# A change to a kernel

A Trainium2 kernel in raw Bass. Each change is traced through the code before it is run; then its result is given, and at the end why.

## The inputs

From the reference program:

~~~python
kernel_name = 'mk_recurrent_d1_jaxref_r8_1e2448'
~~~

The reference program's inputs, by name, type and shape:

~~~text
L0_attn_hidden_states: float32 [2, 512, 512]
L0_attn_in_proj_w: float32 [18560, 512]
L0_attn_conv_w: float32 [10240, 1, 4]
L0_attn_conv_b: float32 [10240]
L0_attn_dt_bias: float32 [128]
L0_attn_D: float32 [128]
L0_attn_norm_w: float32 [8192]
L0_attn_out_proj_w: float32 [512, 8192]
L0_ffn_w1: int32 [5504, 64]
L0_ffn_s1: float32 [11008]
L0_ffn_w2: int32 [5504, 64]
L0_ffn_s2: float32 [11008]
L0_ffn_w3: int32 [5504, 64]
L0_ffn_s3: float32 [11008]
~~~

## The kernel

This version passes the check below. Parts that the changes do not touch are left out, as marked.

~~~python
from contextlib import ExitStack
import concourse.bass as bass
from concourse import mybir
ALU = mybir.AluOpType
ACT = mybir.ActivationFunctionType
F32 = mybir.dt.float32
R32 = mybir.dt.float32r
I32 = mybir.dt.int32
P = 128
SEQS, SEQ, DIM = 2, 512, 512
KT = DIM // P
HEADS, HD = 128, 64
GROUPS, CHUNK = 8, 128
INTER = HEADS * HD
GCH = INTER // GROUPS
HALF = GCH // 2
GH = HEADS // GROUPS
NC = SEQ // CHUNK
TT = SEQS * SEQ // P
CONVS = GCH // P + 2
TILES = GCH // P
BODIES = SEQS * GROUPS
NQ = 4
Q_DT, Q_DEC, Q_CS, Q_CD = range(NQ)
# ... lines 25 to 29 left out
X_POS = [0, 2, 4, 5, 6, 7, 8, 9]
BC_POS = [1, 3]
class Body:
    def __init__(self, n, seq, group):
        self.n, self.seq, self.group = n, seq, group
    def plus(self, d):
        m = self.seq + d
        if m == self.seq:
            return self
        return Body(self.n + d, m % SEQS, self.group + m // SEQS if m // SEQS else self.group)
    def exists(self):
        return not isinstance(self.n, int) or 0 <= self.n < BODIES
    def is_number(self, n):
        return isinstance(self.n, int) and self.n == n
def at(body, k, d):
    k += d
    return body.plus(k // TILES), k % TILES
def wait(eng, sem, count):
    if isinstance(count, int) and count <= 0:
        return
    eng.wait_ge(sem, count)
FILL, DRAIN = Body(-1, 1, -1), Body(BODIES, 0, GROUPS)
def over_bodies(eng, step, ahead, begin=None):
    for n in range(BODIES):
        for k in range(TILES):
            if n == 0 and begin:
                begin(k)
            step(Body(n, n % SEQS, n // SEQS), k)
            if n == BODIES - 1:
                ahead(k)
    for k in range(3):
        step(DRAIN, k)
def group_exists(group):
    return not isinstance(group, int) or 0 <= group < GROUPS
def gate_piece(body, k):
    if body.seq == 1 and k >= 2:
        group, pos = body.group + 1, k - 2
    elif body.seq == 0 and k < 2:
        group, pos = body.group, k + 6
# ... lines 69 to 74 left out
    nx = body.plus(1)
# ... lines 76 to 78 left out
        pe.matmul(dst, a_hi, b_hi, start=(i == 0), stop=False)
        pe.matmul(dst, a_hi, b_lo, start=False, stop=False)
# ... lines 81 to 87 left out
def build(nc, x, w_conv, w_gate, w_out, w_dt, conv_p, norm_p, head_p, consts, w1q, w1s, w3q, w3s,
# ... lines 89 to 91 left out
    cs_d = nc.dram_tensor("cs_d", (SEQS, HEADS, SEQ), F32).ap()
    e_d = nc.dram_tensor("e_d", (SEQS, HEADS, SEQ), F32).ap()
    hp_d = nc.dram_tensor("hp_d", (SEQS, P, NQ, GROUPS, TILES, 2 * NC), F32).ap()
    mamba_d = nc.dram_tensor("mamba_d", (TT, P, DIM), F32).ap()
    with ExitStack() as ctx:
        def sem(name):
            return ctx.enter_context(nc.semaphore(name))
# ... lines 99 to 101 left out
        mask = alloc(ctx, "mask", [P])
# ... lines 103 to 105 left out
        conv_hi = [alloc(main, f"conv_hi{i}", [KT, P], R32) for i in range(3)]
        conv_lo = [alloc(main, f"conv_lo{i}", [KT, P], R32) for i in range(3)]
        raw_x = alloc(main, "raw_x", [2, DIM])
        raw_b = alloc(main, "raw_b", [DIM])
        raw_g = alloc(main, "raw_g", [DIM])
# ... lines 111 to 114 left out
        gate_hi = [alloc(main, f"gate_hi{h}", [KT, HALF], R32) for h in range(2)]
        gate_lo = [alloc(main, f"gate_lo{h}", [KT, HALF], R32) for h in range(2)]
# ... lines 117 to 120 left out
        gm = alloc(main, "gm", [NC, CHUNK])
        b_tok = alloc(main, "b_tok", [NC, P])
        gate = alloc(main, "gate", [4, SEQ])
        lm = [alloc(main, f"lm{i}", [2 * NC, CHUNK]) for i in range(3)]
        hp = [alloc(main, f"hp{h}", [NQ, TILES, 2 * NC]) for h in range(2)]
# ... lines 126 to 131 left out
        stage = alloc(pre, "stage", [NQ, GROUPS, TILES, 2 * NC])
# ... lines 133 to 174 left out
        bank = [ctx.enter_context(nc.psum_tensor(f"bank{i}", [P, 512], F32)) for i in range(8)]
        ps_a, ps_g, ps_x, ps_y = bank[0:4]
        ps_o = bank[4:8]
        qt_bank = bank[4:8]
# ... lines 179 to 190 left out
        dtp_done = sem("dtp_done")
# ... lines 192 to 194 left out
        pa = sem("pa")
        pd = sem("pd")
        qt_tr = sem("qt_tr")
        qt_ev = sem("qt_ev")
        cs_out = [sem(f"cs_out{b}") for b in range(SEQS)]
        e_out = [sem(f"e_out{b}") for b in range(SEQS)]
        hp0_ev = sem("hp0_ev")
        hp_out = sem("hp_out")
        init_p = sem("init_p")
        rawx_in = [sem(f"rawx_in{i}") for i in range(2)]
        rawb_in = sem("rawb_in")
        rawg_in = sem("rawg_in")
        rawo_in = sem("rawo_in")
        hp_in = [sem(f"hp_in{i}") for i in range(2)]
        row_in = [sem(f"row_in{i}") for i in range(3)]
        ec_in = [sem(f"ec_in{i}") for i in range(2)]
        whi_x, whi_b, whi_g, whi_o = sem("whi_x"), sem("whi_b"), sem("whi_g"), sem("whi_o")
        ws_o = sem("ws_o")
        wlo_x, wlo_b, wlo_g, wlo_o = sem("wlo_x"), sem("wlo_b"), sem("wlo_g"), sem("wlo_o")
        xp_done, bp_done = sem("xp_done"), sem("bp_done")
        tap0_x, tap0_b = sem("tap0_x"), sem("tap0_b")
        taps_x, taps_b = sem("taps_x"), sem("taps_b")
# ... lines 217 to 220 left out
        gm_mm, gm_done = sem("gm_mm"), sem("gm_done")
# ... lines 222 to 225 left out
        min_done, exp_done, sc_done = sem("min_done"), sem("exp_done"), sem("sc_done")
        yd_done, yo_done = sem("yd_done"), sem("yo_done")
# ... lines 228 to 254 left out
        N_SOFT = 3
        N_EXPS = NC + 1
        N_CUM = 4 + NC
        def z_bc(body, i):
            return xt[:, 3, :] if body.n == 0 and i == 1 else z[:, 2, :]
        def wait_hp(eng, body):
            if body.n == 0:
                eng.wait_ge(hp0_ev, NQ)
            else:
                eng.wait_ge(hp_in[body.seq], 16 * (body.group + body.seq))
# ... lines 265 to 268 left out
        def _(sp):
            for t in range(NC):
                sp.dma_start(x_in[:, t, :], x_t[t]).then_inc(x_in_s[t], 16)
# ... lines 272 to 283 stand in the diff
                nx = body.plus(1)
                if k == 3 and nx.exists() and body.exists():
# ... lines 286 to 300 stand in the diff
                        sp.wait_ge(e_out[bd.n], 16)
                    wait(sp, add_done, TILES * bd.n + ke - 1)
                    for j in range(2):
                        sp.dma_start(ec[ke % 2][HD * j:HD * j + HD, :],
                                     e_d[bd.seq, GH * bd.group + 2 * ke + j, CHUNK:SEQ].partition_broadcast(HD)
                                     ).then_inc(ec_in[ke % 2], 16)
                bd, k1 = at(body, k, 1)
                for group, pos in out_piece(bd, k1):
                    wait(sp, wlo_o, TILES * group + pos)
                    sp.dma_start(raw_o[:, :], w_out[group, pos]).then_inc(rawo_in, 16)
                for group, pos in gate_piece(bd, k1):
                    wait(sp, wlo_g, 8 * group + pos)
                    sp.dma_start(raw_g[:, :], w_gate[group, pos]).then_inc(rawg_in, 16)
# ... lines 314 to 326 stand in the diff
                    v = [t[:, :].rearrange("p (k j) -> p k j", k=KT)[:, :, 0:m_rows] for t in (q_raw[i], q_s[i])]
                    sp.dma_start(v[0], wq[:, :, bass.ds(m * P, m_rows)]).then_inc(q_in[i], 16)
# ... lines 329 to 333 left out
            def ahead(s):
# ... lines 335 to 340 left out
            over_bodies(sp, step, ahead)
# ... lines 342 to 363 left out
        def _(pe):
# ... lines 365 to 382 left out
            def conv(body, k):
                bd, kx = at(body, k, 3)
                if bd.exists():
                    m = TILES * bd.n + kx
                    pe.wait_ge(wlo_x, m + 1)
                    wait(pe, taps_x, 3 * m)
                    t = slice(bd.seq * SEQ, (bd.seq + 1) * SEQ)
                    split_mm(pe, ps_a[:, :], [
                        (conv_hi[kx % 2][:, q, :], conv_lo[kx % 2][:, q, :], xn_hi[:, q, t], xn_lo[:, q, t])
                        for q in range(KT)]).then_inc(xp_done, 1)
# ... lines 393 to 409 left out
            def gate_mm(body, k):
                nx = body.plus(1)
                bd, kg = at(body, k, 2)
# ... lines 413 to 431 left out
            def out_mm(body, k):
                n = TILES * body.n + k
                po, ko = at(body, k, -2)
                if po.exists():
# ... lines 436 to 439 left out
                    for c in range(NC):
# ... lines 441 to 444 left out
                        first, last = ko == 0, ko == TILES - 1
# ... lines 446 to 449 left out
            def extra(body, k):
# ... lines 451 to 482 left out
            def turn_x(body, k):
                n = TILES * body.n + k
                bd, k1 = at(body, k, 1)
                if bd.exists():
                    pe.wait_ge(xs_done, TILES * bd.n + k1 + 1)
                    wait(pe, st_done, n + 1)
                    for c in range(NC):
                        mm = pe.transpose(ps_x[:, c * P:(c + 1) * P], xt[:, k1 % 4, c * P:(c + 1) * P], ident[:, :])
                    mm.then_inc(tx_done, 1)
            def step(body, k):
                y_off(body, k)
                conv(body, k)
                y_diag(body, k)
                gate_mm(body, k)
                out_mm(body, k)
                extra(body, k)
                turn_x(body, k)
# ... lines 500 to 505 left out
            def steps_dt(b, dst):
                pe.wait_ge(xnhi_done, NC * (b + 1))
                pe.wait_ge(xnlo_done, NC * (b + 1))
                split_mm(pe, dst[:, :], [
                    (wdt_hi[:, k, :], wdt_lo[:, k, :], xn_hi[:, k, b * SEQ:(b + 1) * SEQ],
                     xn_lo[:, k, b * SEQ:(b + 1) * SEQ]) for k in range(KT)]).then_inc(dtp_done, 1)
            def turn_q(b):
                for q in range(NQ):
                    for c in range(NC):
                        mm = pe.transpose(qt_bank[q][:, c * P:(c + 1) * P], qt[q][:, NC * b + c, :], ident[:, :])
                    mm.then_inc(qt_tr, 1)
            pe.wait_ge(ident_in, 16)
            for t in range(NC):
                turn(t)
# ... lines 520 to 541 stand in the diff
                wait(pe, fm_done, 2 * m - 2 + b)
                mm = split_mm(pe, bank[4 * k + 2 * b + i][0:rows, :], [
                    (up_hi[i][k][:, kk, 0:rows], up_lo[i][k][:, kk, 0:rows], xn_hi[:, kk, t], xn_lo[:, kk, t])
                    for kk in range(KT)])
                if i == last:
                    mm.then_inc(up_done, 1)
            def ahead(s):
                if s == 6:
                    pe.wait_ge(taps_x, 3 * TILES * BODIES)
                    up(0, 0, P, 0, 0)
                if s == 7:
# ... lines 553 to 559 stand in the diff
            over_bodies(pe, step, ahead, begin)
            pe.wait_ge(rs_done, BODIES)
            up(0, 0, P, 1, 0, 0)
            pe.wait_ge(acc_done, NC * BODIES)
            def tile(m, k, rows):
                for b in range(SEQS):
# ... lines 566 to 584 left out
        def _(act):
            def round_x(body, k):
                bd, kx = at(body, k, 4)
                if bd.exists():
                    m = TILES * bd.n + kx
                    act.wait_ge(rawx_in[kx % 2], 16 * (TILES // 2 * bd.n + kx // 2 + 1))
                    wait(act, xp_done, m - 1)
                    act.activation(conv_hi[kx % 2][:, :, :], raw_x[:, kx % 2, :].rearrange("p (k j) -> p k j", k=KT),
                                   ACT.Copy).then_inc(whi_x, 1)
            def raw_bc(body, k):
                nx = body.plus(1)
                if k in (4, 5) and nx.exists():
# ... lines 597 to 600 left out
                    pos = BC_POS[i]
# ... lines 602 to 609 left out
            def round_gate(body, k):
                for group, pos in gate_piece(body, k):
                    act.wait_ge(rawg_in, 16 * (8 * group + pos + 1))
                    wait(act, gate_done, 2 * TILES * (group - 1) + TILES + (4 if pos < 4 else 8))
                    act.activation(gate_hi[pos // 4][:, pos % 4, :], raw_g[:, :], ACT.Copy).then_inc(whi_g, 1)
# ... lines 615 to 636 left out
            def work_a(body, k):
                bd, k1 = at(body, k, 1)
                if bd.exists():
                    m = TILES * bd.n + k1
                    if k1 == 0:
                        wait_hp(act, bd)
                    act.wait_ge(min_done, m + 1)
                    for u in range(2 * NC):
                        e = act.activation(lm[m % 3][:, u, :], lm[m % 3][:, u, :], ACT.Exp,
                                           bias=hp[bd.seq][:, Q_CS, k1, u:u + 1])
                    e.then_inc(exp_done, 1)
            def silu_gate(bd, kg):
                m = TILES * bd.n + kg
                act.wait_ge(gev_done, m + 1)
                act.activation(gate[:, kg % 4, :], gate[:, kg % 4, :], ACT.Silu).then_inc(gs_done, 1)
            def silu_x(bd, kx):
                m = TILES * bd.n + kx
                act.wait_ge(taps_x, 3 * m + 3)
                wait(act, y1_done, m - 3)
                act.activation(xt[:, kx % 4, :], z[:, kx % 2, :], ACT.Silu).then_inc(xs_done, 1)
            def gate_raw(body, k):
                bd, kg = at(body, k, 2)
                if bd.exists():
                    m = TILES * bd.n + kg
                    act.wait_ge(gate_done, m + 1)
                    wait(act, yg_done, m - 3)
                    act.activation(gate[:, kg % 4, :], ps_g[:, :], ACT.Copy).then_inc(gev_done, 1)
            def silu_bc(nx, i):
                act.wait_ge(taps_b, 3 * (2 * nx.n + i) + 3)
                if i == 0:
                    wait(act, bt_mm, nx.n)
                else:
# ... lines 669 to 675 stand in the diff
                    pos = X_POS[kx]
                    act.wait_ge(xp_done, m + 1)
# ... lines 678 to 688 stand in the diff
                    wait(act, o_done, n - 2)
                    act.activation(y_hi[:, kp % 2, :], yt[:, kp % 2, :], ACT.Copy).then_inc(hi_done, 1)
                    if kp == 0:
                        wait(act, ss_mm, pv.n)
                        wait(act, sqa_done, (TILES - 1) * pv.n)
                    else:
                        wait(act, sqa_done, (TILES - 1) * pv.n + kp - 1)
                    if pv.is_number(0) and kp == 0:
                        act.wait_ge(pd, 2 * (N_CUM + 2))
                        for b in range(SEQS):
# ... lines 699 to 723 stand in the diff
                work_b(body, k)
            half = [slice(NC * b, NC * (b + 1)) for b in range(SEQS)]
            def round_xn(b):
                for t in range(NC * b, NC * b + NC):
                    act.wait_ge(xnt_done, t + 1)
                    act.activation(xn_hi[:, :, t * P:(t + 1) * P],
# ... lines 730 to 735 stand in the diff
                act.wait_ge(dtp_done, b + 1)
                act.activation(qt[Q_DEC][:, half[b], :].rearrange("p c l -> p (c l)"), src[:, :],
# ... lines 738 to 744 stand in the diff
                act.dma_start(cs_d[b].rearrange("h (c l) -> h c l", c=NC), qt[Q_CS][:, half[b], :]).then_inc(cs_out[b], 16)
                act.activation(ecs[:, half[b], :], qt[Q_CS][:, half[b], :], ACT.Exp).then_inc(pa, 1)
                for c in range(NC * b, NC * b + NC):
                    act.activation(qt[Q_DEC][:, c, :], qt[Q_CS][:, c, :], ACT.Exp, bias=qt[Q_CS][:, c, CHUNK - 1:CHUNK],
                                   scale=-1.0).then_inc(pa, 1)
                act.wait_ge(pa, (N_SOFT + N_EXPS) * b + N_SOFT + 1)
                act.dma_start(e_d[b].rearrange("h (c l) -> h c l", c=NC), ecs[:, half[b], :]).then_inc(e_out[b], 16)
            def first_hp():
                for q in range(NQ):
                    act.wait_ge(qt_tr, q + 1)
# ... lines 755 to 770 stand in the diff
            act.dma_start(cw_all[:, :, :, :], conv_p).then_inc(small_in, 16)
            act.dma_start(mask[:, :], consts[1]).then_inc(small_in, 16)
            act.dma_start(nw_all[:, :, :], norm_p).then_inc(small_in, 16)
            act.wait_ge(wdt_in, 16)
# ... lines 775 to 807 stand in the diff
                    act.wait_ge(val_done[i], m + 1)
                    if i < 2:
                        wait(act, up_done, 2 * m - 2)
                        act.activation(up_hi[i][k][:, :, 0:rows],
                                       q_s[i][:, :].rearrange("p (k j) -> p k j", k=KT)[:, :, 0:rows],
                                       ACT.Copy).then_inc(fhi_done[i], 1)
                    else:
                        act.activation(w2_hi[0:rows, m, :], q_s[i][0:rows, :], ACT.Copy).then_inc(fhi_done[i], 1)
            def ahead(s):
                if s == 5:
                    act.wait_ge(bs_done, 2 * BODIES)
                    act.wait_ge(wlo_g, 8 * GROUPS)
# ... lines 820 to 826 stand in the diff
            def hidden(m, k, rows):
                for b in range(SEQS):
# ... lines 829 to 831 left out
                for b in range(SEQS):
                    act.wait_ge(fm_done, 2 * m + b + 1)
                    act.activation(h_hi[0:rows, m, b * SEQ:(b + 1) * SEQ], fh[0:rows, b, :],
                                   ACT.Copy).then_inc(hhi_done, 1)
# ... lines 836 to 843 left out
        def _(dve):
            def taps(bd, pos, dst, src, ready, done, i):
                dve.wait_ge(ready, i + 1)
                for d in range(1, 4):
                    if d > 1:
# ... lines 849 to 854 stand in the diff
                    m = TILES * bd.n + k1
                    dve.wait_ge(exp_done, m + 1)
                    if k1 == 0:
                        dve.wait_ge(gm_done, bd.n + 1)
                    lm_c = lm[m % 3][:, :, :].rearrange("p (j c) l -> p j (c l)", j=2)
                    dve.scalar_tensor_tensor(lm_c, lm_c, 1.0, gm[:, :, :].rearrange("p c l -> p (c l)").unsqueeze(1)
                                             .broadcast_to((P, 2, SEQ)), ALU.mult, ALU.mult).then_inc(sc_done, 1)
            def step(body, k):
                n = TILES * body.n + k
                nx = body.plus(1)
                pv, kp = at(body, k, -1)
                before = body.plus(-1)
# ... lines 867 to 870 left out
                if body.exists():
# ... lines 872 to 874 left out
                    wait(dve, yd_done, n)
                    dve.tensor_tensor(by_head(xdt[:, :]), by_head(ps_x[:, :]),
                                      per_token(hp[body.seq], Q_DT, k, NC), ALU.mult).then_inc(xdt_done, 1)
                    wait(dve, st_mm, n)
                    dve.tensor_tensor(by_head(xw[:, :]), by_head(ps_x[:, 0:(NC - 1) * P]),
                                      per_token(hp[body.seq], Q_DEC, k, NC - 1), ALU.mult).then_inc(xw_done, 1)
                if pv.exists():
                    dve.wait_ge(yo_done, n)
# ... lines 883 to 899 stand in the diff
                    dve.wait_ge(rv_done, before.n + 1)
                    dve.wait_ge(o_done, TILES * (before.n + 1))
                    dve.wait_ge(zero_done, 1)
                    wait(dve, acc_done, NC * before.n)
                    for c in range(NC):
# ... lines 905 to 919 stand in the diff
                if body.exists():
                    dve.wait_ge(yd_done, n + 1)
                    wait(dve, lo_done, n - 1)
                    wait(dve, sq_done, n - 1)
                    dve.scalar_tensor_tensor(yt[:, k % 2, :], xt[:, k % 4, :], dc_all[:, body.group, k:k + 1], ps_y[:, :],
                                             ALU.mult, ALU.add).then_inc(y1_done, 1)
# ... lines 926 to 939 left out
                bd, kx = at(body, k, 3)
# ... lines 941 to 968 left out
            def cumulate(b):
                n_pd = (N_CUM + 2) * b + 1
                dve.wait_ge(pa, (N_SOFT + N_EXPS) * b + N_SOFT)
                dve.wait_ge(pd, n_pd)
                dve.tensor_tensor(qt[Q_DT][:, half[b], :], qt[Q_DT][:, half[b], :], ecs[:, half[b], :],
                                  ALU.add).then_inc(pd, 1)
                dve.wait_ge(pd, n_pd + 1)
                dve.tensor_scalar(qt[Q_DT][:, half[b], :], qt[Q_DT][:, half[b], :], DT_MIN, DT_MAX, ALU.max,
                                  ALU.min).then_inc(pd, 1)
                dve.wait_ge(pd, n_pd + 2)
                dve.tensor_scalar(qt[Q_CD][:, half[b], :], qt[Q_DT][:, half[b], :], heads[:, 2:3], None,
                                  ALU.mult).then_inc(pd, 1)
                dve.wait_ge(pd, n_pd + 3)
                for c in range(NC * b, NC * b + NC):
                    dve.tensor_tensor_scan(qt[Q_CS][:, c, :], ones[:, :], qt[Q_CD][:, c, :], 0.0, ALU.mult,
                                           ALU.add).then_inc(pd, 1)
            def weigh(b):
                dve.wait_ge(pa, (N_SOFT + N_EXPS) * (b + 1))
                dve.wait_ge(pd, (N_CUM + 2) * b + N_CUM)
                dve.tensor_tensor(qt[Q_DEC][:, half[b], :], qt[Q_DEC][:, half[b], :], qt[Q_DT][:, half[b], :],
# ... lines 989 to 994 stand in the diff
            dve.wait_ge(wdt_s, 1)
            dve.tensor_tensor(wdt_lo[:, :, :], wdt_raw[:, :, :], wdt_hi[:, :, :].bitcast(F32),
                              ALU.subtract).then_inc(wdtlo_s, 1)
# ... lines 998 to 1003 left out
            dve.tensor_copy(d_row[:, :], heads[:, 1:2].broadcast_to((P, P))).then_inc(pick_done, 1)
            for j in range(2):
                dve.tensor_copy(pick[:, j, :], ident[:, :].rearrange("p (t j) -> p j t", j=2)[:, j, :]
                                ).then_inc(pick_done, 1)
# ... lines 1008 to 1029 stand in the diff
                    if i < 2:
                        cols = [t[:, :].rearrange("p (k j) -> p k j", k=KT)[:, :, 0:rows] for t in (q_raw[i], q_s[i])]
                        dve.tensor_scalar(cols[0][0:64], cols[0][0:64], 4, None,
# ... lines 1033 to 1042 left out
                for i in parts:
                    cols = ([t[:, :].rearrange("p (k j) -> p k j", k=KT)[:, :, 0:rows] for t in (q_raw[i], q_s[i])]
                            if i < 2 else [q_raw[i][0:rows, :], q_s[i][0:rows, :]])
                    dve.wait_ge(nib_done[i], 2 * m + 2)
                    dve.scalar_tensor_tensor(cols[1], cols[0], 1.0, cols[1], ALU.mult, ALU.mult
                                             ).then_inc(val_done[i], 1)
# ... lines 1049 to 1055 stand in the diff
                for b in range(SEQS):
                    dve.wait_ge(fs_done, 2 * m + b + 1)
                    wait(dve, hlo_done, 2 * m + b - 1)
                    dve.tensor_tensor(fh[0:rows, b, :], bank[4 * k + 2 * b + 1][0:rows, :], fa[0:rows, b, :],
                                      ALU.mult).then_inc(fm_done, 1)
            staggered(dve, unpack, hidden)
            for t in range(TT):
                dve.wait_ge(g_done, t + 1)
                dve.wait_ge(s_in[t % 2], 32 * (t // 2 + 1))
                dve.tensor_tensor(fh[:, t % 2, :], fh[:, t % 2, :], fa[:, t % 2, :], ALU.mult).then_inc(r1_done, 1)
        @block.gpsimd
# ... lines 1067 to 1073 stand in the diff
                if b == 0:
# ... lines 1075 to 1080 stand in the diff
                before = body.plus(-1)
                if k == 1 and before.exists():
# ... lines 1083 to 1085 left out
                if pv.exists():
# ... lines 1087 to 1092 left out
                    pool.tensor_tensor(yt[:, kp % 2, :], yt[:, kp % 2, :], gate[:, kp % 4, :], ALU.mult
                                       ).then_inc(yg_done, 1)
                bd, kx = at(body, k, 4)
# ... lines 1096 to 1108 left out
                for group, pos in out_piece(body, k):
                    pool.wait_ge(whi_o, TILES * group + pos + 1)
                    pool.tensor_tensor(wout_lo[pos // 4][:, pos % 4, :], raw_o[:, :],
                                       wout_hi[pos // 4][:, pos % 4, :].bitcast(F32), ALU.subtract).then_inc(wlo_o, 1)
# ... lines 1113 to 1116 left out
                if pv.exists():
                    pool.wait_ge(hi_done, n)
                    wait(pool, o_done, n - 2)
                    pool.tensor_tensor(y_lo[:, kp % 2, :], yt[:, kp % 2, :], y_hi[:, kp % 2, :].bitcast(F32),
                                       ALU.subtract).then_inc(lo_done, 1)
                if k == 6 and body.is_number(0):
# ... lines 1123 to 1130 stand in the diff
                    if i < 2:
                        v = q_s[i][:, :].rearrange("p (k j) -> p k j", k=KT)[:, :, 0:rows]
                        pool.tensor_tensor(up_lo[i][k][:, :, 0:rows], v, up_hi[i][k][:, :, 0:rows].bitcast(F32),
                                           ALU.subtract).then_inc(flo_done[i], 1)
                    else:
                        pool.tensor_tensor(w2_lo[0:rows, m, :], q_s[i][0:rows, :], w2_hi[0:rows, m, :].bitcast(F32),
                                           ALU.subtract).then_inc(flo_done[i], 1)
            def ahead(s):
                if s in (5, 6):
                    unpack(0, 0, P, UP[s - 5:s - 4])
            over_bodies(pool, step, ahead)
            unpack(1, 1, P, UP)
            unpack(0, 0, P, DOWN)
            pool.wait_ge(mamba_out, 16 * SEQS)
# ... lines 1145 to 1154 left out
def over_tiles(eng, tile, first=1):
# ... lines 1156 to 1174 left out
def kernel(**inputs):
# ... lines 1176 to 1188 left out
    w_conv = conv_order(x_w, b_w, c_w, 2).reshape(KT, P, GROUPS, CONVS, P).transpose(2, 3, 1, 0, 4)
    w_gate = g_w.reshape(KT, P, GROUPS, 2, HALF).transpose(2, 3, 0, 1, 4)
# ... lines 1191 to 1213 left out
    ins = dict(x=a["attn_hidden_states"], w_conv=w_conv.reshape(GROUPS, CONVS, P, DIM),
               w_gate=w_gate.reshape(GROUPS, 8, P, DIM), w_out=w_out, w_dt=w_dt, conv_p=conv_p, norm_p=norm_p,
# ... lines 1216 to 1224 left out
~~~

## The check

Each version is built for the chip and then run in the instruction-level simulator with its race detector on. The run must end, and the outputs must be finite and agree with the reference within bounds. A version can fail by a data race, a semaphore race, a deadlock, NaN or inf, wrong values, a read of memory that it has not written, or a refusal by the build. The simulator fills memory that was never written with NaN and refuses most reads of bytes that still belong to an earlier tile.

## Change 1, to the kernel above

~~~diff
--- before.py
+++ after.py
@@ -272,12 +272,22 @@
             def load_hp(body):
                 wait(sp, st_done, TILES * (body.n - 1))
                 sp.dma_start(hp[body.seq][:, :, :, :], hp_d[body.seq, :, :, body.group]).then_inc(hp_in[body.seq], 16)
+            def load_rows(body, k):
+                bd, kr = at(body, k, 3)
+                if bd.exists():
+                    m = TILES * bd.n + kr
+                    if bd.n < SEQS and kr == 0:
+                        sp.wait_ge(cs_out[bd.n], 16)
+                    wait(sp, yd_done, m - 2)
+                    sp.dma_start(lm[m % 3][:, :, :].rearrange("p (j c) l -> p j (c l)", j=2),
+                                 cs_d[bd.seq, GH * bd.group + 2 * kr:GH * bd.group + 2 * kr + 2, :]
+                                 .partition_broadcast(P)).then_inc(row_in[m % 3], 16)
             def step(body, k):
                 for bd, i in bc_piece(body, k + 1):
                     wait(sp, wlo_b, 2 * bd.n + i)
                     sp.dma_start(raw_b[:, :], w_conv[bd.group, BC_POS[i]]).then_inc(rawb_in, 16)
                 bx, kx = at(body, k, 5)
-                if bx.exists() and (bx.n, kx) not in ((0, 0), (0, 1)):
+                if bx.exists():
                     if kx > 0:
                         wait(sp, wlo_x, TILES * bx.n + kx - 1)
                     sp.dma_start(raw_x[:, kx % 2, :], w_conv[bx.group, X_POS[kx]]).then_inc(rawx_in[kx % 2], 16)
@@ -286,15 +296,7 @@
                     if body.is_number(0):
                         sp.wait_ge(hp_out, 16 * SEQS)
                     load_hp(nx)
-                bd, kr = at(body, k, 3)
-                if bd.exists():
-                    m = TILES * bd.n + kr
-                    if bd.n < SEQS and kr == 0:
-                        sp.wait_ge(cs_out[bd.n], 16)
-                    wait(sp, yd_done, m - 2)
-                    sp.dma_start(lm[m % 3][:, :, :].rearrange("p (j c) l -> p j (c l)", j=2),
-                                 cs_d[bd.seq, GH * bd.group + 2 * kr:GH * bd.group + 2 * kr + 2, :]
-                                 .partition_broadcast(P)).then_inc(row_in[m % 3], 16)
+                load_rows(body, k)
                 bd, ke = at(body, k, 1)
                 if bd.exists():
                     if bd.n < SEQS and ke == 0:
@@ -314,13 +316,30 @@
                 if k == 4 and body.is_number(BODIES - 1):
                     sp.wait_ge(acc_done, NC * (BODIES - 1))
                     sp.dma_start(mamba_d[0:NC].rearrange("t p d -> p t d"), acc[:, 0:NC, :]).then_inc(mamba_out, 16)
-            step(FILL, 1)
-            for i in range(2):
-                sp.dma_start(raw_x[:, i, :], w_conv[0, X_POS[i]]).then_inc(rawx_in[i], 16)
+            def load_x(kx):
+                wait(sp, wlo_x, kx - 1)
+                sp.dma_start(raw_x[:, kx % 2, :], w_conv[0, X_POS[kx]]).then_inc(rawx_in[kx % 2], 16)
+            def load_gate(pos):
+                wait(sp, wlo_g, pos)
+                sp.dma_start(raw_g[:, :], w_gate[0, pos]).then_inc(rawg_in, 16)
+            sp.dma_start(raw_b[:, :], w_conv[0, BC_POS[0]]).then_inc(rawb_in, 16)
+            load_x(0)
+            load_gate(0)
             for t in range(NC, TT):
                 sp.dma_start(x_in[:, t, :], x_t[t]).then_inc(x_in_s[t], 16)
-            for k in range(2, TILES):
-                step(FILL, k)
+            load_x(1)
+            sp.wait_ge(wlo_b, 1)
+            sp.dma_start(raw_b[:, :], w_conv[0, BC_POS[1]]).then_inc(rawb_in, 16)
+            load_gate(1)
+            load_gate(2)
+            load_x(2)
+            load_rows(FILL, 5)
+            load_gate(3)
+            load_x(3)
+            load_rows(FILL, 6)
+            load_gate(4)
+            load_gate(5)
+            step(FILL, 7)
             def load_up(m, m_rows):
                 for i, (wq, ws) in enumerate(((w1q, w1s), (w3q, w3s))):
                     wait(sp, flo_done[i], m)
@@ -520,22 +539,25 @@
             pe.wait_ge(wdtlo_s, 1)
             steps_dt(0, ps_a)
             extra(FILL, 3)
+            conv(FILL, 5)
             for t in range(NC, TT):
                 turn(t)
             pe.wait_ge(pick_done, 3)
             for j in range(2):
                 mm = pe.matmul(ps_x[:, HD * j:HD * j + HD], d_row[:, :], pick[:, j, :], start=True, stop=True)
             mm.then_inc(dmm_done, 1)
-            conv(FILL, 5)
             extra(FILL, 4)
+            conv(FILL, 6)
             pe.wait_ge(xnlo_done, TT)
-            pe.wait_ge(pd, N_CUM + 1)
+            pe.wait_ge(pd, N_CUM + 2)
             turn_q(0)
-            conv(FILL, 6)
             steps_dt(1, ps_y)
             gate_mm(FILL, 6)
+            conv(FILL, 7)
             extra(FILL, 6)
-            step(FILL, 7)
+            gate_mm(FILL, 7)
+            extra(FILL, 7)
+            turn_x(FILL, 7)
             def up(m, k, rows, b, i, last=1):
                 t = slice(b * SEQ, (b + 1) * SEQ)
                 pe.wait_ge(flo_done[i], m + 1)
@@ -553,7 +575,7 @@
                     pe.wait_ge(gev_done, TILES * BODIES)
                     up(0, 0, P, 0, 1)
             def begin(k):
-                if k == 1:
+                if k == 2:
                     pe.wait_ge(pd, 2 * (N_CUM + 2))
                     pe.wait_ge(qt_ev, NQ)
                     turn_q(1)
@@ -669,7 +691,7 @@
                     wait(act, yo_done, TILES * (nx.n - 1))
                 act.activation(b_t[:, :] if i == 0 else c_t[:, nx.seq, :], z_bc(nx, i), ACT.Silu
                                ).then_inc(bs_done, 1)
-            def work_b_x(body, k):
+            def raw_x_conv(body, k):
                 bd, kx = at(body, k, 3)
                 if bd.exists():
                     m = TILES * bd.n + kx
@@ -678,11 +700,26 @@
                     wait(act, xs_done, m - 1)
                     act.activation(z[:, kx % 2, :], ps_a[:, :], ACT.Identity, scale=cw_all[:, bd.group, pos, 3:4],
                                    bias=cw_all[:, bd.group, pos, 4:5]).then_inc(tap0_x, 1)
-            def work_b(body, k, with_x=True):
+            def silus(body, k):
+                nx = body.plus(1)
+                for d in range(2):
+                    bd, kg = at(body, k, d)
+                    if bd.exists():
+                        silu_gate(bd, kg)
+                bd, kx = at(body, k, 2)
+                if bd.exists():
+                    silu_x(bd, kx)
+                if k in (4, 6) and nx.exists():
+                    silu_bc(nx, k // 2 - 2)
+            def late_silu(body, k):
+                bd, kx = at(body, k, 3)
+                if bd.exists():
+                    silu_x(bd, kx)
+            def work_b(body, k):
                 n = TILES * body.n + k
-                nx = body.plus(1)
-                if with_x:
-                    work_b_x(body, k)
+                raw_x_conv(body, k)
+                if k % 2 == 0:
+                    silus(body, k)
                 pv, kp = at(body, k, -1)
                 if pv.exists():
                     act.wait_ge(yg_done, n)
@@ -699,25 +736,9 @@
                             act.wait_ge(e_out[b], 16)
                     act.activation((sq_sum if kp == 0 else sq)[:, :], yt[:, kp % 2, :], ACT.Square,
                                    scale=GCH ** -0.5).then_inc(sq_done, 1)
-                if k % 2 == 1:
-                    gate_raw(body, k)
-                else:
-                    for d in range(2):
-                        bd, kg = at(body, k, d)
-                        if bd.exists():
-                            silu_gate(bd, kg)
-                    bd, kx = at(body, k, 2)
-                    if bd.exists():
-                        silu_x(bd, kx)
-                    gate_raw(body, k)
-                    if k in (4, 6) and nx.exists() and not nx.is_number(0):
-                        silu_bc(nx, k // 2 - 2)
-                    if k == 6 and nx.is_number(0):
-                        silu_bc(nx, 0)
-                        silu_bc(nx, 1)
-                    bd, kx = at(body, k, 3)
-                    if bd.exists():
-                        silu_x(bd, kx)
+                gate_raw(body, k)
+                if k % 2 == 0:
+                    late_silu(body, k)
             def step(body, k):
                 work_a(body, k)
                 weights(body, k)
@@ -730,6 +751,9 @@
                                    bank[4 + t % 4][:, :].rearrange("p (k j) -> p k j", k=KT), ACT.Copy
                                    ).then_inc(xnhi_done, 1)
             def softplus(b, src):
+                soft_exp(b, src)
+                soft_ln(b)
+            def soft_exp(b, src):
                 n_pa = (N_SOFT + N_EXPS) * b
                 if b == 0:
                     act.wait_ge(small_in, 16 * 4)
@@ -738,7 +762,8 @@
                                ACT.Abs, bias=heads[:, 0:1]).then_inc(pa, 1)
                 act.wait_ge(pa, n_pa + 1)
                 act.activation(soft[:, half[b], :], qt[Q_DEC][:, half[b], :], ACT.Exp, scale=-1.0).then_inc(pa, 1)
-                act.wait_ge(pa, n_pa + 2)
+            def soft_ln(b):
+                act.wait_ge(pa, (N_SOFT + N_EXPS) * b + 2)
                 act.activation(ecs[:, half[b], :], soft[:, half[b], :], ACT.Ln, bias=1.0).then_inc(pa, 1)
             def decays(b):
                 act.wait_ge(pd, (N_CUM + 2) * b + N_CUM)
@@ -755,16 +780,6 @@
                     act.activation(hp[0][:, q, :, :].rearrange("p k (j c) -> p c k j", c=NC),
                                    qt_bank[q][:, :].rearrange("p (c g k j) -> p g c k j", c=NC, g=GROUPS, j=2)[:, 0],
                                    ACT.Copy, scale=-1.0 if q == Q_CS else 1.0).then_inc(hp0_ev, 1)
-            def stage_hp(b):
-                if b:
-                    act.wait_ge(hp_out, 16 * b)
-                for q in range(NQ):
-                    act.wait_ge(qt_tr, NQ * b + q + 1)
-                    act.activation(stage[:, q, :, :, :].rearrange("p g k (j c) -> p c (g k) j", c=NC),
-                                   qt_bank[q][:, :].rearrange("p (c u j) -> p c u j", c=NC, j=2),
-                                   ACT.Copy, scale=-1.0 if q == Q_CS else 1.0).then_inc(qt_ev, 1)
-                act.wait_ge(qt_ev, NQ * (b + 1))
-                act.dma_start(hp_d[b], stage[:, :, :, :, :]).then_inc(hp_out, 16)
             act.dma_start(ident[:, :], consts[0]).then_inc(ident_in, 16)
             act.dma_start(wdt_raw[:, :, :], w_dt).then_inc(wdt_in, 16)
             act.dma_start(heads[:, :], head_p).then_inc(small_in, 16)
@@ -775,33 +790,42 @@
             act.activation(wdt_hi[:, :, :], wdt_raw[:, :, :], ACT.Copy).then_inc(wdt_s, 1)
             round_xn(0)
             round_bc(FILL, 2)
-            round_gate(FILL, 2)
+            round_x(FILL, 4)
+            round_x(FILL, 5)
             softplus(0, ps_a)
-            round_x(FILL, 4)
             raw_bc(FILL, 4)
             round_bc(FILL, 4)
-            round_gate(FILL, 3)
+            raw_x_conv(FILL, 5)
             decays(0)
-            work_b(FILL, 5)
             round_xn(1)
             raw_bc(FILL, 5)
-            round_gate(FILL, 4)
+            raw_x_conv(FILL, 6)
+            round_x(FILL, 6)
             first_hp()
-            round_x(FILL, 5)
-            work_b_x(FILL, 6)
-            round_gate(FILL, 5)
-            softplus(1, ps_y)
-            round_x(FILL, 6)
-            round_gate(FILL, 6)
-            stage_hp(0)
-            work_b(FILL, 6, False)
-            step(FILL, 7)
-            decays(1)
+            silu_x(Body(0, 0, 0), 0)
+            silu_bc(Body(0, 0, 0), 0)
+            silu_bc(Body(0, 0, 0), 1)
+            gate_raw(FILL, 6)
+            silu_x(Body(0, 0, 0), 1)
+            work_a(FILL, 7)
+            raw_x_conv(FILL, 7)
+            round_x(FILL, 7)
+            soft_exp(1, ps_y)
+            gate_raw(FILL, 7)
+            soft_ln(1)
+            def begin(k):
+                if k == 1:
+                    decays(1)
+            def send_hp(k):
+                for b in range(SEQS):
+                    if k == b + 1:
+                        act.wait_ge(qt_ev, NQ * (b + 1))
+                        act.dma_start(hp_d[b], stage[:, :, :, :, :]).then_inc(hp_out, 16)
             def step(body, k):
                 work_a(body, k)
                 weights(body, k)
-                if body.n == 0 and k == 1:
-                    stage_hp(1)
+                if body.n == 0:
+                    send_hp(k)
                 work_b(body, k)
             def unpack(m, k, rows, parts):
                 for i in parts:
@@ -820,7 +844,7 @@
                     act.wait_ge(wlo_o, TILES * GROUPS)
                 if s in (5, 6):
                     unpack(0, 0, P, UP[s - 5:s - 4])
-            over_bodies(act, step, ahead)
+            over_bodies(act, step, ahead, begin)
             unpack(1, 1, P, UP)
             act.wait_ge(acc_done, NC * BODIES)
             unpack(0, 0, P, DOWN)
@@ -849,6 +873,25 @@
                         dve.wait_ge(done, 3 * i + d - 1)
                     dve.scalar_tensor_tensor(dst[:, d:SEQ], src[:, 0:SEQ - d], cw_all[:, bd.group, pos, 3 - d:4 - d],
                                              dst[:, d:SEQ], ALU.mult, ALU.add).then_inc(done, 1)
+            def mask_gm(body, k):
+                n = TILES * body.n + k
+                nx = body.plus(1)
+                if k == 7 and nx.exists():
+                    dve.wait_ge(gm_mm, nx.n + 1)
+                    wait(dve, sc_done, n + 1)
+                    dve.tensor_tensor(gm[:, :, :], ps_g[:, :].rearrange("p (c l) -> p c l", c=NC),
+                                      mask[:, :].unsqueeze(1).broadcast_to((P, NC, CHUNK)), ALU.mult
+                                      ).then_inc(gm_done, 1)
+            def smallest(body, k):
+                bd, kr = at(body, k, 2)
+                if bd.exists():
+                    m = TILES * bd.n + kr
+                    if kr == 0:
+                        wait_hp(dve, bd)
+                    dve.wait_ge(row_in[m % 3], 16 * (m // 3 + 1))
+                    dve.scalar_tensor_tensor(lm[m % 3][:, :, :],
+                                             hp[bd.seq][:, Q_CS, kr, :].unsqueeze(2).broadcast_to((P, 2 * NC, CHUNK)),
+                                             -1.0, lm[m % 3][:, :, :], ALU.mult, ALU.min).then_inc(min_done, 1)
             def scores(body, k):
                 bd, k1 = at(body, k, 1)
                 if bd.exists():
@@ -883,17 +926,14 @@
                     dve.wait_ge(ec_in[kp % 2], 32 * (TILES // 2 * pv.n + kp // 2 + 1))
                     dve.tensor_tensor(ec[kp % 2][:, :], ps_y[:, P:NC * P], ec[kp % 2][:, :], ALU.mult
                                       ).then_inc(t0_done, 1)
+                if n == 1:
+                    weigh(1)
                 if k == 0 and body.exists():
                     dve.wait_ge(bt_mm, body.n + 1)
                     wait(dve, st_mm, n)
                     dve.tensor_copy(b_tok[:, :, :], ps_g[:, :].rearrange("p (c n) -> p c n", c=NC)
                                     ).then_inc(bt_done, 1)
-                if k == 7 and nx.exists():
-                    dve.wait_ge(gm_mm, nx.n + 1)
-                    wait(dve, sc_done, n + 1)
-                    dve.tensor_tensor(gm[:, :, :], ps_g[:, :].rearrange("p (c l) -> p c l", c=NC),
-                                      mask[:, :].unsqueeze(1).broadcast_to((P, NC, CHUNK)), ALU.mult
-                                      ).then_inc(gm_done, 1)
+                mask_gm(body, k)
                 if k in (4, 5) and nx.exists():
                     taps(nx, BC_POS[k - 4], z_bc(nx, k - 4), ps_g, tap0_b, taps_b, 2 * nx.n + k - 4)
                 if k == 2 and before.exists():
@@ -905,15 +945,7 @@
                         t = NC * before.seq + c
                         dve.scalar_tensor_tensor(acc[:, t, :], ps_o[c][:, :], rstd[:, c:c + 1], acc[:, t, :],
                                                  ALU.mult, ALU.add).then_inc(acc_done, 1)
-                bd, kr = at(body, k, 2)
-                if bd.exists():
-                    m = TILES * bd.n + kr
-                    if kr == 0:
-                        wait_hp(dve, bd)
-                    dve.wait_ge(row_in[m % 3], 16 * (m // 3 + 1))
-                    dve.scalar_tensor_tensor(lm[m % 3][:, :, :],
-                                             hp[bd.seq][:, Q_CS, kr, :].unsqueeze(2).broadcast_to((P, 2 * NC, CHUNK)),
-                                             -1.0, lm[m % 3][:, :, :], ALU.mult, ALU.min).then_inc(min_done, 1)
+                smallest(body, k)
                 crowded = (k == 2 and before.exists()) or (k in (4, 5) and nx.exists())
                 if not crowded:
                     scores(body, k)
@@ -989,6 +1021,20 @@
                                   ALU.mult).then_inc(pd, 1)
                 dve.tensor_copy(qt[Q_CD][:, half[b], :],
                                 ecs[:, half[b], CHUNK - 1:CHUNK].broadcast_to((P, NC, CHUNK))).then_inc(pd, 1)
+            def stage_hp(b):
+                if b:
+                    dve.wait_ge(hp_out, 16 * b)
+                for q in range(NQ):
+                    dve.wait_ge(qt_tr, NQ * b + q + 1)
+                    if b == 0:
+                        dve.wait_ge(hp0_ev, q + 1)
+                    dst = stage[:, q, :, :, :].rearrange("p g k (j c) -> p c (g k) j", c=NC)
+                    src = qt_bank[q][:, :].rearrange("p (c u j) -> p c u j", c=NC, j=2)
+                    if q == Q_CS:
+                        dve.tensor_scalar(dst, src, -1.0, None, ALU.mult).then_inc(qt_ev, 1)
+                    else:
+                        dve.tensor_copy(dst, src).then_inc(qt_ev, 1)
+            first = Body(0, 0, 0)
             moments(range(NC))
             combine(0)
             norm(0)
@@ -1008,22 +1054,30 @@
             relu_dt(0, ps_a)
             norm(1)
             cumulate(0)
-            taps(Body(0, 0, 0), BC_POS[0], z_bc(Body(0, 0, 0), 0), ps_g, tap0_b, taps_b, 0)
+            taps(first, BC_POS[0], z_bc(first, 0), ps_g, tap0_b, taps_b, 0)
+            taps(first, X_POS[0], z[:, 0, :], ps_a, tap0_x, taps_x, 0)
             weigh(0)
-            taps(Body(0, 0, 0), X_POS[0], z[:, 0, :], ps_a, tap0_x, taps_x, 0)
             low_xn(1)
+            taps(first, BC_POS[1], z_bc(first, 1), ps_g, tap0_b, taps_b, 1)
             dve.wait_ge(dmm_done, 1)
             for j in range(2):
                 o = slice(HD * j, HD * j + HD)
                 dve.tensor_copy(dc_all[o, :, :], ps_x[o, o].rearrange("p (g k) -> p g k", g=GROUPS)
                                 ).then_inc(dc_done, 1)
             dve.wait_ge(dc_done, 2)
-            taps(Body(0, 0, 0), BC_POS[1], z_bc(Body(0, 0, 0), 1), ps_g, tap0_b, taps_b, 1)
-            step(FILL, 6)
+            taps(first, X_POS[1], z[:, 1, :], ps_a, tap0_x, taps_x, 1)
+            smallest(FILL, 6)
+            stage_hp(0)
+            mask_gm(FILL, 7)
+            scores(FILL, 7)
+            smallest(FILL, 7)
+            taps(first, X_POS[2], z[:, 0, :], ps_a, tap0_x, taps_x, 2)
             relu_dt(1, ps_y)
-            cumulate(1)
-            step(FILL, 7)
-            weigh(1)
+            def begin(k):
+                if k == 1:
+                    cumulate(1)
+                if k == 2:
+                    stage_hp(1)
             def unpack(m, k, rows, parts):
                 for i in parts:
                     dve.wait_ge(q_in[i], 32 * (m + 1))
@@ -1049,7 +1103,7 @@
             def ahead(s):
                 if s in (5, 6):
                     unpack(0, 0, P, UP[s - 5:s - 4])
-            over_bodies(dve, step, ahead)
+            over_bodies(dve, step, ahead, begin)
             unpack(1, 1, P, UP)
             unpack(0, 0, P, DOWN)
             def hidden(m, k, rows):
@@ -1067,7 +1121,7 @@
         def _(pool):
             pool.memset(neg_half[:, :], -0.5).then_inc(init_p, 1)
             pool.memset(one[:, :], 1.0).then_inc(init_p, 1)
-            for b in range(SEQS):
+            def deviation(b):
                 t = slice(NC * b, NC * b + NC)
                 pool.wait_ge(bn_done, 2 * NC * (b + 1))
                 pool.tensor_scalar(ln_r[:, t], mv[:, t, 1], EPS, None, ALU.add).then_inc(lnr_done, 1)
@@ -1075,6 +1129,20 @@
                     pool.wait_ge(init_p, 1)
                 pool.wait_ge(lnr_done, 2 * b + 1)
                 pool.tensor_tensor(ln_r[:, t], ln_r[:, t], neg_half[:, t], ALU.pow).then_inc(lnr_done, 1)
+            def low_x(kx):
+                pool.wait_ge(whi_x, kx + 1)
+                pool.tensor_tensor(conv_lo[kx % 2][:, :, :], raw_x[:, kx % 2, :].rearrange("p (k j) -> p k j", k=KT),
+                                   conv_hi[kx % 2][:, :, :].bitcast(F32), ALU.subtract).then_inc(wlo_x, 1)
+            def low_bc(i):
+                pool.wait_ge(whi_b, i + 1)
+                pool.tensor_tensor(conv_lo[2][:, :, :], raw_b[:, :].rearrange("p (k j) -> p k j", k=KT),
+                                   conv_hi[2][:, :, :].bitcast(F32), ALU.subtract).then_inc(wlo_b, 1)
+            def split_gate(pos):
+                pool.wait_ge(rawg_in, 16 * (pos + 1))
+                pool.tensor_copy(gate_hi[pos // 4][:, pos % 4, :], raw_g[:, :]).then_inc(whi_g, 1)
+                pool.wait_ge(whi_g, pos + 1)
+                pool.tensor_tensor(gate_lo[pos // 4][:, pos % 4, :], raw_g[:, :],
+                                   gate_hi[pos // 4][:, pos % 4, :].bitcast(F32), ALU.subtract).then_inc(wlo_g, 1)
             def step(body, k):
                 n = TILES * body.n + k
                 pv, kp = at(body, k, -1)
@@ -1123,8 +1191,20 @@
                     pool.wait_ge(hp_out, 16 * SEQS)
                     pool.wait_ge(qt_tr, NQ * SEQS)
                     pool.memset(acc[:, :, :], 0.0).then_inc(zero_done, 1)
-            for k in range(2, TILES):
-                step(FILL, k)
+            deviation(0)
+            low_bc(0)
+            low_x(0)
+            deviation(1)
+            split_gate(0)
+            low_x(1)
+            low_bc(1)
+            split_gate(1)
+            split_gate(2)
+            split_gate(3)
+            low_x(2)
+            split_gate(4)
+            low_x(3)
+            split_gate(5)
             def unpack(m, k, rows, parts):
                 for i in parts:
                     pool.wait_ge(fhi_done[i], m + 1)
~~~

### Trace

1. The diff, hunk by hunk.
 - SP: `load_rows` is factored out of `step` (lm, `row_in`, `cs_out`, `yd_done`). The FILL steps become an explicit list of `raw_b` loads, `load_x`, `load_gate`, `load_rows`, then `step(FILL, 7)`.
 - PE: `conv(FILL, 5)` moves ahead of the second-half `turn(t)` loop and dmm. `conv(FILL, 6)` moves ahead of `turn_q(0)`. The `pd` wait rises to `N_CUM + 2`. FILL step 7 is spelled out. `turn_q(1)` moves to `begin(2)`.
 - ACT: `work_b` is split into `raw_x_conv`, `silus`, `late_silu`; softplus is split into `soft_exp` and `soft_ln`. `stage_hp` leaves, `send_hp` is added for the DMA. `round_x(FILL, 4)` and `round_x(FILL, 5)` move ahead of `softplus(0, ps_a)`. `decays(1)` moves to `begin(1)`.
 - DVE: `mask_gm`, `smallest` are factored out. `stage_hp` arrives (stage, banks 4-7, `qt_ev`). `cumulate(1)` goes to `begin(1)`, `weigh(1)` to n == 1, `stage_hp(1)` to `begin(2)`.
 - Pool: `deviation`, `low_x`, `low_bc`, `split_gate` replace the loop and the FILL steps.

2. SP counts. `load_x(0..3)` write slots 0, 1, 0, 1; `load_x(2)` waits `wlo_x` 1, `load_x(3)` waits 2. `step(FILL, 7)` has `at(body, k, 5)` giving (0, 4) and waits `wlo_x` 3. Pool reads `raw_x` last and signals `wlo_x`, so each refill follows the last reader. `load_gate(1)` waits `wlo_g` 1, `load_gate(5)` waits 5, matching `split_gate`. Position 6 comes from `gate_piece` at (0, 0), inside `step(FILL, 7)`. These agree.

3. Is the new Pool `split_gate` legal and ordered? It copies SBUF `raw_g` to SBUF `gate_hi`, waits on its own `whi_g` at pos + 1, then subtracts. No PSUM operand, and GpSimd's own read after write is fenced by that wait. `whi_g` gets positions 0-5 here and later ones from ACT's `round_gate`; ACT's position 6 belongs to body 0, k = 0. Its `rawg_in` wait of 16·7 needs SP's load of position 6, which waits `wlo_g` 6, so it follows Pool's last FILL piece. That handover is ordered.

4. `stage_hp` on DVE against `first_hp` on ACT: both read banks 4-7. For b = 0 DVE waits `hp0_ev` at q + 1, so ACT has finished bank 4 + q before DVE reads it. The Trainium skill says any two engines in one bank and quadrant collide, reads included; the line `dve.wait_ge(hp0_ev, q + 1)` separates them.

5. Does b = 1 deadlock? DVE: `cumulate(1)` at `begin(1)` needs pa (3 + 5) + 3 = 11, given by `soft_exp(1)` and `soft_ln(1)` before the loop. ACT `decays(1)` needs pd 10 + 8 = 18 from `cumulate(1)`. DVE `weigh(1)` at n = 1 needs pa 16 from `decays(1)`. PE `begin(2)` needs pd 20 and `qt_ev` 4. DVE `begin(2)` needs `hp_out` 16, from ACT `send_hp(1)` in step (0, 1), which needs only `qt_ev` 4. ACT `send_hp(2)` needs `qt_ev` 8 from DVE. No cycle shows.

6. Could `out_mm` at (0, 2) overwrite banks 4-7 while DVE still stages b = 1? The old path had ACT wait `qt_ev` 8 before `hi_done` 1; that is gone. `out_mm`'s waits are at left-out lines, so any `qt_ev` wait there cannot be seen. PE runs `y_diag(0, 2)` earlier in the step; it plausibly needs `xdt_done` 3, which DVE gives after `stage_hp(1)`, but its waits are also left out. This point stays open and does not carry the verdict.

7. Now `ps_a` in the prelude. PE does `steps_dt(0, ps_a)`, incrementing `dtp_done` to 1. Two readers follow: ACT in `softplus(0, ps_a)` (Abs of `src`) and DVE in `relu_dt(0, ps_a)`. Then `conv(FILL, 5)`: `at` gives body 0, kx = 0, m = 0, and it writes the same `ps_a[:, :]`. What does it wait for? `pe.wait_ge(wlo_x, 1)`, and `wait(pe, taps_x, 0)`, which returns at once since count <= 0.

8. Does `wlo_x` 1 imply that the readers are done? Backwards: `wlo_x` 1 comes from Pool `low_x(0)`, after `whi_x` 1. That comes from ACT `round_x(FILL, 4)`, which waits `rawx_in[0]` 16 and `xp_done` at −1 (skipped). ACT order is now `round_xn(0)`, `round_bc(FILL, 2)`, `round_x(FILL, 4)`, `round_x(FILL, 5)`, `softplus(0, ps_a)`. So `whi_x` 1 can arrive before ACT's `ps_a` read is even issued. In the old order softplus stood before `round_x(FILL, 4)`, so `wlo_x` 1 followed the read; that link is lost.

9. And the DVE reader? In the old PE order `conv(FILL, 5)` stood after `turn(t)` for t = 4..7 and those need the `norm(1)` result, which DVE issues after `relu_dt(0, ps_a)`. In the new order the conv precedes these turns. Neither `wlo_x` nor `taps_x` involves `relu_dt`. Both orderings are lost at once.

10. Could something between close it? Between `steps_dt(0, ps_a)` and the conv only `extra(FILL, 3)` stands. Its body is left out; the visible partners tie this piece to `wlo_b`, `conv_hi[2]` and `ps_g`. `wlo_b` 1 comes from Pool `low_bc(0)` after ACT `round_bc(FILL, 2)`, which also precedes softplus. No printed line ties it to `pa` or `pd`. The visible part of `split_mm` issues matmuls. So nothing printed orders PE's write of bank 0 after the two reads. The skill's PSUM account says a TensorE write against a ScalarE or VectorE read of one bank and quadrant collides rather than stalling.

11. Later convs: `conv(FILL, 6)` has m = 1 and waits `taps_x` 3, from `taps(first, X_POS[0], ...)` on DVE, which follows ACT's `tap0_x`, the reader of `ps_a`. `conv(FILL, 7)` waits `taps_x` 6 likewise. These are ordered; only the first conv is exposed.

12. Is `steps_dt(1, ps_y)` exposed in the same way? Its readers are `soft_exp(1, ps_y)` and `relu_dt(1, ps_y)`, and the next `ps_y` writes are in body 0 and need results DVE issues after `relu_dt(1)`, such as `xdt` for y_diag. No comparable loss shows.

13. Weighing: the one decided fault is bank 0, where `conv(FILL, 5)` may overwrite `ps_a` while softplus and `relu_dt` of sequence 0 still read it. It occurs early in the prelude and does not depend on timing for a detector of orderings. The unseen body of `extra` is the only way out. The forecast is a data race.

Verdict before the run: it fails with a data race (chance of passing: 14 in 100).

### Result

The version failed with a data race.

~~~text
PsumBankConflict: PSUM bank conflict (core 0): Activation READ(bank0) and the earlier PE WRITE(bank0) both use PSUM bank 0, partitions 0-31, and nothing orders them: the earlier instruction is PE instruction #47 and engine Activation is only synchronized with PE instructions through #28.
Prior Instruction I-1471 :  PE Matmult out=[dt.float32@bank0_set:[[512, 128], [1, 512]]] in=[dt.float32r@xn_hi_set+2048:[[4096, 128], [1, 512]], dt.float32r@conv_hi0_set+256:[[512, 128], [1, 128]]] start_tensor_calc=False stop_tensor_calc=False tile_size=(128, 128) tile_position=(0, 0) 
Current Instruction I-11705 : ACT Activation wait:S[dtp_done]>=1 out=[dt.float32@qt1_set:[[1024, 128], [1, 512]]] in=[dt.float32@bank0_set:[[512, 128], [1, 512]], dt.float32@heads_set:[[3, 128], [1, 1]], 1, 0] func=ActivationFunctionType.Abs  update:S[pa]++1
~~~

## Trying a fix

Steps 7 to 10 found it: PE #47 is a `conv(FILL, 5)` matmul into bank 0; the Activation is the Abs of `soft_exp(0, ps_a)`, synchronized with PE only through #28 by `dtp_done`. PE must wait for both readers: `pa` 1 for Abs, `pd` 1 for `relu_dt`.

~~~diff
--- before.py
+++ after.py
@@ -540,4 +540,6 @@
             steps_dt(0, ps_a)
             extra(FILL, 3)
+            pe.wait_ge(pa, 1)
+            pe.wait_ge(pd, 1)
             conv(FILL, 5)
             for t in range(NC, TT):
~~~

`pa` 1 is the Abs itself. `cumulate` adds 7 to `pd` and `decays(0)` awaits 8, so the first increment is `relu_dt(0)`. Later increments follow the counted ones, and neither reader visibly needs this conv, so no deadlock shows. The remaining risk is a hidden second race: `ps_y` after `soft_exp(1)` is likely covered by `gev_done` through `extra(FILL, 7)`, a left-out line. Chance of passing: 82 in 100.

The patched version passed the check.

The pass bears out that the two waits together order this conv after the bank's readers; the patched version was not run on a chip. This cures the fault. No run tested either wait alone, and that `relu_dt(0)` gives `pd` 1 is inferred, since its body is left out. The conv gives up its overlap with the two reads but keeps its place before the turns. No other place to mend shows.

## Why change 1 failed

A wait for operands frees no bank unless it also implies the readers: a PSUM write needs every reader of the old contents behind it. Before the change, ACT's issue order made `wlo_x` imply its read, and the turns likely covered DVE's. By the Trainium skill's PSUM account, a chip is exposed too: a TensorE write meeting a ScalarE read in one bank and quadrant raises an error and can corrupt the read, and the value could also be overwritten first.

The trace in hindsight. The forecast was right; steps 7, 8 and 10 decided it and hold.

Step 9 rested partly on a guess: the body of `turn` is left out, so its need for `norm(1)` is inferred. Step 10 rested on the unseen body of `extra`; the message settles that it does not order ACT's read. The DVE half is not named by the message, and no run removed the `pd` wait to test it.

Step 6's doubt about `out_mm` and banks 4-7 rests on left-out lines; the patched version adds nothing there and passed, so the check found no race there. Step 12 argues only from DVE results and gives no order for ACT's read of `ps_y` in `soft_exp(1, ps_y)`; the pass shows that the check found no race there either.

To carry over. When a prelude is reordered so that a matmul reuses a PSUM bank sooner, list every access of another engine to that bank and quadrant that must come before it, readers of the old contents first, and find for each the wait, or the chain of waits, that puts the matmul after it; an operand-ready wait such as `wlo_x` may have covered a reader only through the old issue order.
